# A change to a kernel

A Trainium2 kernel in raw Bass. Each change is traced through the code before it is run; then its result is given, and at the end why.

## The inputs

The reference program's inputs, by name, type and shape:

~~~text
x: float32 [3125, 256]
src: int32 [50000]
dst: int32 [50000]
edge_attr_64: float32 [50000, 64]
L0_gnn_W1: float32 [64, 256]
L0_gnn_b1: float32 [256]
L0_gnn_W2: float32 [256, 256]
L0_gnn_b2: float32 [256]
L0_gnn_U1: float32 [512, 256]
L0_gnn_c1: float32 [256]
L0_gnn_U2: float32 [256, 256]
L0_gnn_c2: float32 [256]
L0_mix_wq: float32 [256, 256]
L0_mix_wk: float32 [256, 256]
L0_mix_wv: float32 [256, 256]
L0_mix_wo: float32 [256, 256]
L0_mix_bo: float32 [256]
L0_mix_ln_k_g: float32 [64]
L0_mix_ln_k_b: float32 [64]
L0_mix_ln_v_g: float32 [64]
L0_mix_ln_v_b: float32 [64]
L0_ffn_gate_w: float32 [256, 16]
L0_ffn_gate_b: float32 [16]
L0_ffn_w1: float32 [16, 256, 512]
L0_ffn_w2: float32 [16, 256, 512]
L0_ffn_w3: float32 [16, 512, 256]
~~~

## The kernel

This version passes the check below. Parts that the changes do not touch are left out, as marked.

~~~python
import concourse.bass as bass
import concourse.mybir as mybir
from contextlib import ExitStack
f32 = mybir.dt.float32
f32r = mybir.dt.float32r
i32 = mybir.dt.int32
ALU = mybir.AluOpType
ACT = mybir.ActivationFunctionType
X = mybir.AxisListType.X
P = 128
N, D, E, RB = 3125, 256, 50000, 64
DC = D // P
NT = -(-N // P)
NP = NT * P
LAST = N - (NT - 1) * P
EG = 512
ET = EG // P
NG = -(-E // EG)
EP = NG * EG
W = 96
FW = 2 * W
NW = -(-NP // FW)
AW = NW * FW
FAR = 1 << 20
HEADS, HD = 4, 64
NX, HF = 16, 512
HC = HF // P
SB = 256
CH = 6
CHUNKS = [(t, t + CH if t + 2 * CH <= NT else NT) for t in range(0, NT - CH, CH)]
# ... lines 31 to 38 stand in the diff
LOWP = (2 * N - 1) // (2 * SB)
NS = CAPB * SB // P
PARTS = ((0, 0), (0, 1), (1, 0))
EPS = 1e-5
MAGIC = 1597463007.0
def nothing():
    pass
def ds(start, size):
    return bass.ds(start, size)
def in_pairs(eng, n, body, peeled=False):
    if peeled:
        body(0, 0, 0)
        body(1, 0, 1)
    with eng.Fori(int(peeled), n // 2) as j:
        body(j * 2, j, 0)
        body(j * 2 + 1, j, 1)
    if n % 2:
        body(n - 1, n // 2, 0)
def last_pair(eng, lastp):
    return eng.value_load(lastp[0:1, 0:1], min_val=LOWP - 1, max_val=CAPB // 2 - 2) + 1
def gps_layer(nc, x_d, src_d, dst_d, first_d, rbf_d, W1_d, b1_d, W2_d, b2_d, U1_d, c1_d, U2_d, c2_d,
              wq_d, wkvT_d, woT_d, bo_d, kg_d, kb_d, vg_d, vb_d, gw_d, gb_d, w1_d, w2_d, w3_d, out_d):
    xn_d = nc.dram_tensor("xn_rows", (NP, D), f32).ap()
    xn2_d = nc.dram_tensor("xn2_rows", (NP, D), f32).ap()
    acc_d = nc.dram_tensor("out_rows", (NP + SB, D), f32).ap()
    ctx = ExitStack()
    with ctx:
        def sb(name, shape, dt=f32):
            return ctx.enter_context(nc.sbuf_tensor(name, shape, dt))
        def sem(name):
            return ctx.enter_context(nc.semaphore(name))
        ident = sb("ident", [P, P])
        ones = sb("ones", [P, P])
        before = sb("before", [P, P])
# ... lines 73 to 76 left out
        W1 = sb("W1", [P, D])
        b1 = sb("b1", [P, DC])
        W2 = sb("W2", [P, DC, D])
        b2bc = sb("b2bc", [P, 2, D])
        U1 = sb("U1", [P, 2 * DC, D])
        c1 = sb("c1", [P, DC])
        U2 = sb("U2", [P, DC, D])
        cb = sb("cb", [P, 2, D])
        wq = sb("wq", [P, DC, D])
        wkv = sb("wkv", [P, DC, 2 * D])
        woT = sb("woT", [P, DC, D])
        kgb = sb("kgb", [P, 2, P])
        vgb = sb("vgb", [P, 2])
        gw = sb("gw", [P, DC, NX])
# ... lines 91 to 99 stand in the diff
        v_c = sb("v_c", [P, NT * 8])
        ssq = sb("ssq", [P, NT * 8])
        kvr = sb("kvr", [P, NT * 8])
        v_p = sb("v_p", [P, DC * 8])
        M = wkv[:, :, 0:D]
        big = sb("big", [P, NT * 2 * D])
        def part(mem, at, *shape):
            size = 1
            for n in shape:
                size *= n
            ap = mem[:, at:at + size]
            if len(shape) == 3:
                return ap.rearrange("p (a b c) -> p a b c", a=shape[0], b=shape[1])
            return ap if len(shape) == 1 else ap.rearrange("p (a b) -> p a b", a=shape[0])
        kvc = part(big, 0, NT, 2 * D)
        agg = part(big, 0, DC, AW)
# ... lines 116 to 122 stand in the diff
        fr = sb("fr", [P, 12 * 1024], f32r)
        h1s = [[part(fr, EG * DC * (2 * i + k), DC, EG) for k in range(2)] for i in range(2)]
        rbs = [part(fr, 4096 + EG * i, EG) for i in range(2)]
# ... lines 126 to 135 left out
        srcs = sb("srcs", [P, NG * ET], i32)
        dstf = sb("dstf", [P, NG * ET])
        rel = sb("rel", [P, NG * ET])
        dsti = rel[:, :].bitcast(i32)
        basef = sb("basef", [P, NG])
        basei = sb("basei", [P, NG], i32)
        left_p = sb("left_p", [P, 1])
        flag = sb("flag", [P, 1], i32)
        rbf = [sb(f"rbf{i}", [P, EG]) for i in range(2)]
        cover = rbf[1][:, 0:NG * ET]
        h1f = sb("h1f", [P, DC, EG])
        oh = [sb(f"oh{i}", [P, ET, FW]) for i in range(2)]
        idx = [sb(f"idx{i}", [P, ET], i32) for i in range(2)]
        sq = [h1f[:, i, :] for i in range(2)]
        oflat = [oh[i][:, :, :].rearrange("p s w -> p (s w)") for i in range(2)]
        xt2 = [oflat[i][:, 0:D].rearrange("p (c q) -> p c q", c=DC) for i in range(2)]
        khs = [oflat[i][:, 0:2 * (P + 2)].rearrange("p (j c) -> p j c", j=2) for i in range(2)]
        vhs = [oflat[i][:, 2 * (P + 2):2 * (P + 2) + D] for i in range(2)]
        hflat = h1f[:, :, :].rearrange("p c e -> p (c e)")
        MX = EV + ET * D * 5
# ... lines 156 to 174 left out
        off = part(big, EV + TX * 9 + 112, NX)
        c_i = sb("c_i", [P, NX], i32)
        texp_f = part(big, EV + TX * 9 + 128, CAPB)
        tcmp = part(big, EV + TX * 10, CAPB, NX)
        onerow = part(big, EV + TX * 10 + CAPB * NX, TX)
        texp = sb("texp", [P, CAPB], i32)
        lastp = sb("lastp", [P, 1], i32)
        posf = part(big, EV + TX * 6 + 0, 2, NT)
        posi = part(hgx, 0, 2, NT).bitcast(i32)
        bits = part(big, EV + TX * 6 + 64, 2, NT).bitcast(i32)
# ... lines 185 to 191 stand in the diff
        tf = [part(big, EV + TX * 3 + 128 * i, NS) for i in range(2)]
        wst = [[part(big, 1024 * (2 * r + i), 4, D) for i in range(2)] for r in range(3)]
        xfl = xnT[:, :, :].rearrange("p c n -> p (c n)")
        tA = [part(xfl, 1024 * i, TC, P) for i in range(2)]
        tB = [part(xfl, 2048 + 1024 * i, TC, 2 * NS) for i in range(2)]
        tE = [part(xfl, 4096 + 512 * i, TC, NS) for i in range(2)]
        xs = [part(xfl, 512 * i, 2, D) for i in range(2)]
        gate = [part(xfl, 1024 + 512 * i, 512) for i in range(2)]
        hidf = [part(xfl, 2048 + 512 * i, 2, SB) for i in range(2)]
        ys = [part(xfl, 3072 + 512 * i, 2, D) for i in range(2)]
        ps = ctx.enter_context(nc.psum_tensor("ps", [P, 8, 512], f32))
# ... lines 203 to 220 stand in the diff
        s_kvr = sem("kv_rstd_made")
        s_kh = sem("k_scaled")
        s_vh = sem("v_scaled")
# ... lines 224 to 244 left out
        s_cov = sem("uncovered_counted")
        s_flag = sem("flag_ready")
        s_gnn = sem("aggregate_done")
        s_xcb = sem("x_plus_biases")
# ... lines 249 to 259 left out
        s_xn2 = sem("xn2_made")
        s_xn2st = [sem(f"xn2_stored{i}") for i in range(2)]
        s_tp2 = sem("xn2_transposed")
# ... lines 263 to 289 left out
        s_o = sem("expert_down_done")
        s_y = sem("expert_out_copied")
        s_acc = sem("x1_stored")
# ... lines 293 to 312 stand in the diff
                    for half in range(2):
                        sp.dma_start(rbf[p][half * RB:(half + 1) * RB, :],
                                     rbf_d[ds(i, 1), :, :].rearrange("a r e -> (a r) e")).then_inc(s_rbf[p], 16)
                in_pairs(sp, NG, load)
            sp.wait_ge(s_flag, 1)
            edges(0, 0)
            left = sp.value_load(flag[0:1, 0:1], min_val=0, max_val=E)
            with sp.If(left > 0):
                with sp.Fori(0, NW) as w:
                    edges((w + 1) * NG, (w + 1) * (NG // 2))
            for t0, end in CHUNKS:
                if t0:
# ... lines 325 to 331 stand in the diff
                if t0 == 0:
                    sp.dma_start(acc_d[NP:, :].rearrange("(t p) d -> p t d", p=P), x[:, 0:SB // P, :])\
# ... lines 334 to 340 stand in the diff
                for r in range(3):
                    if not first:
                        sp.wait_ge(s_wlo[r], i - 1)
                    if r < 2:
                        for m, w_d in enumerate((w1_d, w2_d)):
                            sp.dma_start(wst[r][p][:, 2 * m:2 * m + 2, :],
                                         w_d[ds(e, 1), :, r * SB:(r + 1) * SB].rearrange("e (c p) h -> p (e c) h", p=P))\
                                .then_inc(s_win[r][p], 16)
                    else:
                        sp.dma_start(wst[r][p], w3_d[ds(e, 1), :, :].rearrange("e (c p) h -> p (e c) h", p=P))\
# ... lines 351 to 353 left out
            end = last_pair(sp, lastp)
# ... lines 355 to 358 left out
            for p in range(2):
                sp.wait_ge(s_yst[p], 32 * end + 32)
            sp.dma_start(out_d[:, :], acc_d[0:N, :]).then_inc(s_out, 16)
            sp.wait_ge(s_out, 16)
        @block.gpsimd
        def _(pool):
            steps = [0]
            def link(ins):
                steps[0] += 1
                ins.then_inc(s_pc, 1)
                pool.wait_ge(s_pc, steps[0])
# ... lines 370 to 380 left out
            link(pool.affine_select(out=tok[:, :, :], in_=tok[:, :, :], compare_op=ALU.is_gt, fill=0.0,
                                    base=N, pattern=[[0, 2], [-P, NT]], channel_multiplier=-1))
            link(pool.affine_select(out=valid[:, :], in_=ones[:, 0:1], compare_op=ALU.is_gt, fill=0.0,
                                    base=LAST, pattern=[[0, 1]], channel_multiplier=-1))
            for p in range(2):
                link(pool.memset(khs[p][:, :, P:P + 2], 1.0))
# ... lines 387 to 424 stand in the diff
                    pool.wait_ge(s_msg, n0 + max(i + 1, HB))
                    if type(n0) is not int:
                        pool.sem_inc(s_turn, 1)
                    for s in range(ET):
                        col = i * ET + s
                        pool.indirect_dma_start(hg[i % HB][:, s, :], None, xn_d[:, :],
# ... lines 431 to 469 left out
            def weigh(c, j, p):
                pool.wait_ge(s_eq, c + 1)
                pool.wait_ge(s_tab, c + 1)
                pool.tensor_tensor(tB[p][:, :, NS:2 * NS], tE[p],
                                   wts[:, :, :].rearrange("p k t -> p (k t)")[:, ds(c * TC, TC)].unsqueeze(2)
                                   .to_broadcast([P, TC, NS]), ALU.mult).then_inc(s_hotw, 1)
            in_pairs(pool, 2 * NT // TC, weigh)
            for p in range(2):
                pool.wait_ge(s_xn2st[p], 16 * ((NT + 1 - p) // 2))
            pool.wait_ge(s_tabi, 1)
            def gather_slots(i, p):
                pool.wait_ge(s_xsp, i + 1)
                pool.tensor_copy(idx[p][:, 0:2], tab[:, ds(i * 2, 2)]).then_inc(s_sidx, 1)
# ... lines 483 to 488 left out
            def scatter_slots(i, jp, p):
# ... lines 490 to 492 left out
                pool.tensor_copy(idx[p][:, 2:4], dest[:, ds(i * 2, 2)]).then_inc(s_didx, 1)
                pool.wait_ge(s_tabi, 1)
                pool.wait_ge(s_didx, i + 3)
                for s in range(2):
                    pool.indirect_dma_start(acc_d[:, :], bass.IndirectOffsetOnAxis(idx[p][:, 2 + s:3 + s], 0),
                                            ys[p][:, s, :], None, compute_op=ALU.add).then_inc(s_yst[p], 16)
# ... lines 499 to 502 left out
            end = last_pair(pool, lastp)
# ... lines 504 to 508 left out
            with pool.Fori(3, CAPB // 2) as j:
                with pool.If(end > j - 1):
# ... lines 511 to 514 left out
            for k in range(2):
                scatter_slots(end * 2 - 2 + 2 * k, end - 1 + k, 0)
                scatter_slots(end * 2 - 1 + 2 * k, end - 1 + k, 1)
        @block.scalar
        def _(act):
# ... lines 520 to 562 stand in the diff
            for dst, src in ((U1s[0], U1[:, :, :]), (UMs[0][:, 0:DC, :], U2[:, :, :])):
                act.copy(dst, src).then_inc(s_uhi, 1)
            act.sem_inc(s_silu, 4)
            act.wait_ge(s_sq, NT + 2)
            def edges(n0, h0):
                def rbf_high(i, j, p):
                    act.wait_ge(s_rbf[p], (h0 + j + 1) * 32)
                    act.wait_ge(s_w1, (n0 + i) * 2 + 2)
                    act.copy(rbs[p], rbf[p][:, :]).then_inc(s_rhi, 1)
                def silu(i, p):
                    act.wait_ge(s_hlo, n0 + i + 1)
                    for m in range(DC):
                        act.wait_ge(s_w1, (n0 + i) * 2 + 5 + m)
                        act.activation(h1f[:, m, :], ps[:, 6 * p + m, :], ACT.Silu, bias=b1[:, m:m + 1]).then_inc(s_silu, 1)
                    act.wait_ge(s_w2, (n0 + i) * 2 + 2)
                    act.wait_ge(s_silu, (n0 + i) * 2 + 6)
                    act.copy(h1s[p][0], h1f[:, :, :]).then_inc(s_hhi, 1)
                def tanh(i, p):
                    act.wait_ge(s_zb, (n0 + i) * 2 + 4)
                    act.activation(th[p], th[p], ACT.Tanh, scale=0.5).then_inc(s_th, 1)
# ... lines 583 to 607 left out
            act.copy(UMs[0][:, DC:2 * DC, :], M).then_inc(s_uhi, 1)
# ... lines 609 to 614 left out
            def u1_silu(v, q, n=2):
# ... lines 616 to 623 left out
                act.copy(sts[q][0][:, :, 0:n * P], sst[q][:, :, 0:n * P]).then_inc(s_shi, 1)
            def copy_xt2(t, p):
                act.wait_ge(s_tp2, t + 3)
                act.wait_ge(s_lg, t + 1)
                act.copy(xt2[p], ps[:, 6 + p, 0:D].rearrange("p (c q) -> p c q", c=DC)).then_inc(s_xt2, 1)
            def copy_lg(t, p):
                act.wait_ge(s_lg, t + 3)
                act.copy(lg[:, ds(t, 1), :].rearrange("p a n -> p (a n)"), ps[:, 6 + p, D:D + NX]).then_inc(s_lgc, 1)
# ... lines 632 to 663 left out
            act.activation(exw[:, :], exw[:, :], ACT.Exp).then_inc(s_ex, 1)
            act.sem_inc(s_y, 2)
            def w_high(r, i, j, p, first=False):
# ... lines 667 to 669 left out
                act.copy(ws[r][0], wst[r][p]).then_inc(s_wh[r], 1)
            def slots_high(i, p):
                act.wait_ge(s_xsp, i + 3)
                act.wait_ge(s_h, i * 4 + 4)
                act.copy(xTs[p][0], ps[:, 7, :].rearrange("p (c q) -> p c q", c=DC)).then_inc(s_xhi, 1)
# ... lines 675 to 678 left out
            def hid_high(i, p, q):
                act.wait_ge(s_hid, i * 2 + q + 3)
                act.wait_ge(s_o, i + 1)
                act.copy(hids[p][0][:, 2 * q:2 * q + 2, :], hidf[q]).then_inc(s_hdh, 1)
            def copy_y(i, j, p):
# ... lines 684 to 686 left out
                for s in range(2):
                    last = act.activation(ys[p][:, s, :], ps[:, 4 + p, s * D:(s + 1) * D], ACT.Copy,
                                          scale=wslot[:, ds(i * 2 + s, 1)])
# ... lines 690 to 711 left out
            end = last_pair(act, lastp)
# ... lines 713 to 720 left out
        def _(dve):
            steps = [0]
            def link(ins):
                steps[0] = steps[0] + 1
                ins.then_inc(s_dve, 1)
                dve.wait_ge(s_dve, steps[0])
            def rsqrt(y, v, a, b):
                link(dve.tensor_scalar(a.bitcast(i32), v.bitcast(i32), 1, None, ALU.arith_shift_right))
                link(dve.tensor_scalar(y.bitcast(i32), a.bitcast(i32), -1.0, MAGIC, ALU.mult, ALU.add))
                for _ in range(3):
                    link(dve.tensor_tensor(a, y, y, ALU.mult))
# ... lines 732 to 802 stand in the diff
            dve.sem_inc(s_zb, 2)
# ... lines 804 to 838 stand in the diff
                    dve.tensor_tensor(W2s[1], W2[:, :, :], W2s[0].bitcast(f32), ALU.subtract).then_inc(s_wlow, 1)
            def mix_kv():
                dve.wait_ge(s_mx, 1)
                link(dve.memset(kvt, 0.0))
                for c in range(DC):
                    link(dve.tensor_copy(kv_s, ps[:, 4 + c, P:P + 1]))
                    link(dve.tensor_tensor(kv_t, ps[:, 4 + c, 0:P], kgb[:, 0, :], ALU.mult))
                    link(dve.scalar_tensor_tensor(kv_t, kgb[:, 1, :], kv_s, kv_t, ALU.mult, ALU.add))
                    link(dve.tensor_tensor(kv_r, ps[:, 6, c * P:(c + 1) * P], kgb[:, 0, :], ALU.mult))
                    link(dve.scalar_tensor_tensor(kv_r, kgb[:, 1, :], float(N), kv_r, ALU.mult, ALU.add))
# ... lines 849 to 866 left out
            def edges(n0, w0, w_n, base, rel_t, mix=(nothing, nothing, nothing)):
# ... lines 868 to 872 left out
                def h1_low(i, p):
                    dve.wait_ge(s_hhi, n0 + i + 1)
                    dve.tensor_tensor(h1s[p][1], h1f[:, :, :], h1s[p][0].bitcast(f32), ALU.subtract).then_inc(s_hlo, 1)
                def bias(i, p):
                    for b in range(2):
                        dve.wait_ge(s_w2, (n0 + i) * 2 + 5 + b)
                        dve.tensor_tensor(th[p][:, 2 * b:2 * b + 2, :],
                                          ps[:, 2 + b, :].rearrange("p (s d) -> p s d", s=2),
                                          b2bc[:, :, :], ALU.add).then_inc(s_zb, 1)
# ... lines 882 to 885 left out
                def message(i, h, p):
# ... lines 887 to 889 left out
                    dve.wait_ge(s_hg[b], (w0 * rounds + k + 1) * (16 * ET))
                    dve.scalar_tensor_tensor(msg[p], th[p], 1.0, hg[b], ALU.add, ALU.mult)\
                        .then_inc(s_msg, 1)
                def add_window(i, p):
# ... lines 894 to 897 left out
                    dve.scalar_tensor_tensor(a, ps[:, 4 + p, 0:DC * w_n].rearrange("p (c w) -> p c w", c=DC), 0.5,
                                             a, ALU.mult, ALU.add).then_inc(s_agg, 1)
# ... lines 900 to 931 left out
            with dve.If(left > 0):
                with dve.Fori(0, NW) as w:
                    edges((w + 1) * NG, w + 1, FW, lambda i: w * FW, dstf)
                    dve.tensor_scalar(dstf[:, :], dstf[:, :], float(FW), None, ALU.subtract).then_inc(s_cov, 1)
                    dve.wait_ge(s_cov, w + 3)
            link(dve.tensor_copy(v_a[:, 0:1], agg[:, 0, 0:1]))
            dve.sem_inc(s_gnn, 1)
            dve.wait_ge(s_xcb, NT)
            dve.sem_inc(s_x1, 2)
            def x1(v, q, n):
                dve.wait_ge(s_uo, v + 3)
# ... lines 943 to 949 stand in the diff
                io = iota[:, 0:NX].unsqueeze(1).to_broadcast(shape)
                dve.wait_ge(s_lgc, b + 2)
                link(dve.tensor_tensor(lg[:, q, :], lg[:, q, :], gb[:, :].unsqueeze(1).to_broadcast(shape), ALU.add))
                for k in range(2):
                    m = top[:, k, q]
                    link(dve.tensor_reduce(m, lg[:, q, :], X, ALU.max))
                    link(dve.tensor_tensor(t_a[:, q, :], lg[:, q, :], m.unsqueeze(2).to_broadcast(shape), ALU.is_equal))
                    link(dve.scalar_tensor_tensor(t_a[:, q, :], t_a[:, q, :], -float(NX), io, ALU.mult, ALU.add))
                    link(dve.tensor_reduce(v_a[:, 0:n], t_a[:, q, :], X, ALU.min))
                    link(dve.tensor_tensor(ohx[k][:, q, :], t_a[:, q, :],
                                           v_a[:, 0:n].unsqueeze(2).to_broadcast(shape), ALU.is_equal))
                    if k == 0:
                        link(dve.scalar_tensor_tensor(lg[:, q, :], ohx[0][:, q, :], -3e38, lg[:, q, :],
                                                      ALU.mult, ALU.add))
            for c, (t0, end) in enumerate(CHUNKS):
                for t in range(t0, end, 2):
                    n = min(2, end - t)
                    x1(t // 2, t // 2 % 2, n)
                    if t0 and t < t0 + CH:
                        for k in range(2):
                            xn2(t + k - CH, (t - CH) // 2, k)
                    if t == t0 + 2 and c >= 2:
                        top2(*CHUNKS[c - 2])
# ... lines 973 to 978 stand in the diff
                xn2(t, t // 2, t % 2)
            link(dve.memset(onerow, 1.0))
            top2(CHUNKS[-2][0], NT)
            link(dve.tensor_tensor(exw[:, :], top[:, 1, :], top[:, 0, :], ALU.subtract))
            dve.sem_inc(s_dif, 1)
            for k in range(2):
                link(dve.tensor_scalar(ohx[k][:, NT - 1, :], ohx[k][:, NT - 1, :], valid[:, 0:1], None, ALU.mult))
            link(dve.tensor_tensor(m12, ohx[0], ohx[1], ALU.add))
# ... lines 987 to 1020 left out
            dve.tensor_scalar(lastp[:, :], lastp[:, :], 1, None, ALU.arith_shift_right).then_inc(s_texp, 1)
            def onehots(c, j, p):
# ... lines 1023 to 1025 left out
                dve.tensor_tensor(tE[p], iota[:, 0:NS].unsqueeze(1).to_broadcast([P, TC, NS]), each(hif, NS),
                                  ALU.is_equal).then_inc(s_eq, 1)
                dve.tensor_tensor(tA[p], iota[:, 0:P].unsqueeze(1).to_broadcast([P, TC, P]), each(lof, P), ALU.is_equal)
                dve.wait_ge(s_eq, c + 1)
                dve.tensor_tensor(tB[p][:, :, 0:NS], tE[p], each(tok[:, :, :], NS), ALU.mult).then_inc(s_hot, 1)
            in_pairs(dve, 2 * NT // TC, onehots)
            dve.wait_ge(s_tab, 2 * NT // TC + 2)
            held, row = tf
# ... lines 1034 to 1043 left out
            def w_low(r, i, p):
                dve.wait_ge(s_wh[r], i + 1)
                dve.tensor_tensor(ws[r][1], wst[r][p], ws[r][0].bitcast(f32), ALU.subtract).then_inc(s_wlo[r], 1)
            def slots_low(i, p):
                dve.wait_ge(s_xhi, i + 1)
                dve.tensor_tensor(xTs[p][1], ps[:, 7, :].rearrange("p (c q) -> p c q", c=DC),
                                  xTs[p][0].bitcast(f32), ALU.subtract).then_inc(s_xlo, 1)
            def hidden(i, p, q):
                dve.wait_ge(s_h, i * 4 + 8 + 2 * q + 2)
                dve.wait_ge(s_g, i * 2 + q + 1)
                dve.tensor_tensor(hidf[q], gate[q].rearrange("p (k s) -> p k s", k=2),
                                  ps[:, 2 + q, :].rearrange("p (k s) -> p k s", k=2), ALU.mult).then_inc(s_hid, 1)
# ... lines 1056 to 1075 left out
            end = last_pair(dve, lastp)
            with dve.Fori(0, CAPB // 2 - 1) as j:
                with dve.If(end > j):
                    block_steps(j * 2, 0)
                    block_steps(j * 2 + 1, 1)
            block_steps(end * 2, 0)
            block_steps(end * 2 + 1, 1, last=True)
        @block.tensor
        def _(pe):
            mm = pe.matmul
# ... lines 1086 to 1103 stand in the diff
                pe.wait_ge(s_kh, t + 1)
                pe.wait_ge(s_vh, t + 1)
                for c in range(DC):
                    mm(ps[:, 4 + c, 0:P + 1], vhs[p][:, c * P:(c + 1) * P], khs[p][:, c, 0:P + 1], start=start, stop=stop)
                mm(ps[:, 6, 0:D].rearrange("p (c d) -> p c d", c=DC), ones[:, :], khs[p][:, :, 0:P],
                   start=start, stop=stop).then_inc(s_khp, 1)
# ... lines 1110 to 1139 stand in the diff
            pe.sem_inc(s_w2, 4)
            pe.sem_inc(s_sc, 2)
            pe.wait_ge(s_wlow, 1)
            def mix_a1():
                pe.wait_ge(s_mv, 1)
                for c in range(DC):
                    last = mm(ps[:, 4, c * D:(c + 1) * D], kvt[:, c, :], woT[:, c, :], start=True, stop=True)
# ... lines 1147 to 1240 left out
            pe.sem_inc(s_tp2, 2)
# ... lines 1242 to 1283 left out
            mm(ps[:, 1, 0:TX], ones[:, :], mf, start=True, stop=True).then_inc(s_cnt, 1)
# ... lines 1285 to 1339 left out
            end = last_pair(pe, lastp)
# ... lines 1341 to 1354 left out
def kernel(x, src, dst, edge_attr_64, L0_gnn_W1, L0_gnn_b1, L0_gnn_W2, L0_gnn_b2, L0_gnn_U1, L0_gnn_c1,
# ... lines 1356 to 1364 left out
    rbf = np.pad(np.asarray(edge_attr_64), ((0, EP - E), (0, 0)))
# ... lines 1366 to 1387 left out
~~~

## The check

Each version is built for the chip and then run in the instruction-level simulator with its race detector on. The run must end, and the outputs must be finite and agree with the reference within bounds. A version can fail by a data race, a semaphore race, a deadlock, NaN or inf, wrong values, a read of memory that it has not written, or a refusal by the build. The simulator fills memory that was never written with NaN and refuses most reads of bytes that still belong to an earlier tile.

## Change 1, to the kernel above

~~~diff
--- before.py
+++ after.py
@@ -31,8 +31,10 @@
 NB = -(-NT // 2)
 LAG = 8
 TC = 5
-HALF = 12
-KLAG = 8
+XCUT = (0, 2, 8, 16, NT - 1)
+KLAG = 9
+KVCUT = (0, 6, 12, 18, 22, NT)
+XB = 4
 HB = 4
 CAPB = (2 * N - NX) // SB + NX
 CAPB += CAPB % 2
@@ -91,9 +93,8 @@
         gb = sb("gb", [P, NX])
         x = sb("x_nodes", [P, NT, D])
         xnT = sb("xnT", [P, DC, NP])
-        xn = [sb(f"xn{i}", [P, D]) for i in range(2)]
         st6 = sb("st6", [P, NT, 6])
-        mean = sb("mean", [P, NT])
+        mv = sb("mv", [P, NT, 2])
         rstd = sb("rstd", [P, NT])
         v_a = sb("v_a", [P, NT * 8])
         v_b = sb("v_b", [P, NT * 8])
@@ -116,7 +117,8 @@
         EV = DC * AW
         th = [part(big, EV + ET * D * i, ET, D) for i in range(2)]
         hgx = sb("hgx", [P, 2 * ET * D])
-        xt = [part(hgx, D * i, DC, P) for i in range(2)]
+        r_v, r_u, r_w = (part(hgx, 1536 + 64 * i, 48) for i in range(3))
+        xn = [sb(f"xn{i}", [P, D])[:, :] for i in range(2)] + [part(hgx, 512 + D * i, D) for i in range(2)]
         hg = [part(big, EV + ET * D * (2 + i), ET, D) for i in range(2)] + \
              [part(hgx, ET * D * i, ET, D) for i in range(2)]
         msg = [part(big, EV + ET * D * (4 + i), ET, D) for i in range(2)]
@@ -185,7 +187,7 @@
         lof = part(big, EV + TX * 6 + 128, 2, NT)
         hif = part(big, EV + TX * 6 + 192, 2, NT)
         wts = part(hgx, 64, 2, NT)
-        exw = sb("exw", [P, NT])
+        exw = part(hgx, 128 + 3 * NS, NT)
         tab = part(hgx, 128, NS).bitcast(i32)
         dest = part(hgx, 128 + NS, NS).bitcast(i32)
         wslot = part(hgx, 128 + 2 * NS, NS)
@@ -203,18 +205,21 @@
         s_par = sem("params_in")
         s_wkv = sem("wkv_in")
         s_cen = sem("wkv_centred")
-        s_x = [sem(f"x_in{i}") for i in range(4)]
+        s_x = [sem(f"x_in{i}") for i in range(len(XCUT))]
+        s_cb = sem("node_biases_in")
         s_edge = sem("edge_tables_in")
         s_src = sem("src_in")
         s_const = sem("constants_made")
         s_pc = sem("pool_steps")
         s_xpad = sem("x_padding_zeroed")
         s_dve = sem("vector_steps")
+        s_wsum = sem("wkv_heads_summed")
+        s_left = sem("uncovered_marked")
+        s_seed = sem("kv_rstd_seeded")
         s_xn = sem("xn_made")
-        s_xnst = [sem(f"xn_stored{i}") for i in range(2)]
+        s_xnst = [sem(f"xn_stored{i}") for i in range(XB)]
         s_tp = sem("xn_transposed")
         s_xt = sem("xt_copied")
-        s_xnT = sem("xnT_kept")
         s_kv = sem("kv_projected")
         s_kvd = sem("kv_drained")
         s_sq = sem("squares_summed")
@@ -293,20 +298,39 @@
         s_yst = [sem(f"expert_rows_added{i}") for i in range(2)]
         s_out = sem("out_stored")
         block = ctx.enter_context(nc.Block())
-        NPAR = 23
+        NPAR = 21
         @block.sync
         def _(sp):
-            for k, (a, b) in enumerate(((0, HALF // 2), (HALF // 2, HALF), (HALF, NT - 1))):
+            def row(ap, n, parts=P):
+                return ap.rearrange("(a n) -> a n", a=1).to_broadcast([parts, n])
+            for k, (a, b) in enumerate(zip(XCUT, XCUT[1:])):
                 sp.dma_start(x[:, a:b, :], x_d[a * P:b * P, :].rearrange("(t p) d -> p t d", p=P)).then_inc(s_x[k], 16)
             sp.wait_ge(s_xpad, 1)
-            sp.dma_start(x[0:LAST, NT - 1, :], x_d[(NT - 1) * P:N, :]).then_inc(s_x[3], 16)
+            sp.dma_start(x[0:LAST, NT - 1, :], x_d[(NT - 1) * P:N, :]).then_inc(s_x[-1], 16)
             sp.dma_start(dsti, dst_d).then_inc(s_edge, 16)
             sp.dma_start(basei[:, :], first_d.to_broadcast([P, NG])).then_inc(s_edge, 16)
             sp.dma_start(srcs[:, :], src_d).then_inc(s_src, 16)
-            def store_xn(t, j, p):
+            params = [
+                (W1[0:RB, :], W1_d), (W1[RB:P, :], W1_d), (W2[:, :, :], W2_d.rearrange("(c p) n -> p c n", p=P)),
+                (b1[:, :], b1_d), (b2bc[:, 0, :], row(b2_d, D)), (b2bc[:, 1, :], row(b2_d, D)),
+                (U1[:, :, :], U1_d.rearrange("(c p) n -> p c n", p=P)),
+                (U2[:, :, :], U2_d.rearrange("(c p) n -> p c n", p=P)),
+                (kgb[:, 0, 0:HD], row(kg_d, HD)), (kgb[:, 0, HD:P], row(kg_d, HD)),
+                (kgb[:, 1, 0:HD], row(kb_d, HD)), (kgb[:, 1, HD:P], row(kb_d, HD)),
+                (vgb[0:HD, 0:1], vg_d.rearrange("(n a) -> n a", a=1)),
+                (vgb[HD:P, 0:1], vg_d.rearrange("(n a) -> n a", a=1)),
+                (vgb[0:HD, 1:2], vb_d.rearrange("(n a) -> n a", a=1)),
+                (vgb[HD:P, 1:2], vb_d.rearrange("(n a) -> n a", a=1)),
+                (woT[:, :, :], woT_d.rearrange("(c p) n -> p c n", p=P)),
+                (wq[:, :, :], wq_d.rearrange("(c p) n -> p c n", p=P)),
+                (c1[:, :], c1_d),
+                (gw[:, :, :], gw_d.rearrange("(c p) n -> p c n", p=P)), (gb[:, :], row(gb_d, NX)),
+            ]
+            for t in range(NT):
                 sp.wait_ge(s_xn, t + 1)
-                sp.dma_start(xn_d[ds(t * P, P), :], xn[p][:, :]).then_inc(s_xnst[p], 16)
-            in_pairs(sp, NT, store_xn)
+                sp.dma_start(xn_d[t * P:(t + 1) * P, :], xn[t % XB]).then_inc(s_xnst[t % XB], 16)
+                for dst, src in params[2 * t:2 * t + 2]:
+                    sp.dma_start(dst, src).then_inc(s_par, 16)
             def edges(n0, h0):
                 def load(i, j, p):
                     sp.wait_ge(s_rlo, n0 + i + 1)
@@ -325,7 +349,7 @@
                     with sp.Fori((t0 - CH) // 2, t0 // 2) as j:
                         for p in range(2):
                             sp.wait_ge(s_xn2, j * 2 + p + 1)
-                            sp.dma_start(xn2_d[ds((j * 2 + p) * P, P), :], xn[p][:, :]).then_inc(s_xn2st[p], 16)
+                            sp.dma_start(xn2_d[ds((j * 2 + p) * P, P), :], xn[p]).then_inc(s_xn2st[p], 16)
                 sp.wait_ge(s_x1, (end + 1) // 2 + 2)
                 sp.dma_start(acc_d[t0 * P:end * P, :].rearrange("(t p) d -> p t d", p=P), x[:, t0:end, :])\
                     .then_inc(s_acc, 16)
@@ -334,7 +358,7 @@
                         .then_inc(s_acc, 16)
             for t in range(*CHUNKS[-1]):
                 sp.wait_ge(s_xn2, t + 1)
-                sp.dma_start(xn2_d[t * P:(t + 1) * P, :], xn[t % 2][:, :]).then_inc(s_xn2st[t % 2], 16)
+                sp.dma_start(xn2_d[t * P:(t + 1) * P, :], xn[t % 2]).then_inc(s_xn2st[t % 2], 16)
             sp.wait_ge(s_texp, 1)
             def load_w(i, p, first=False):
                 e = sp.value_load(texp[0:1, ds(i, 1)], min_val=0, max_val=NX - 1)
@@ -387,38 +411,69 @@
             link(pool.iota(spare[:, :], [[0, CAPB], [P, SB // P]], base=NP, channel_multiplier=1,
                            allow_small_or_imprecise_dtypes=True))
             pool.sem_inc(s_const, 1)
-            pool.sem_inc(s_xnT, 2)
-            pool.wait_ge(s_par, 16 * NPAR)
+            pool.wait_ge(s_cb, 32)
             link(pool.tensor_tensor(cb[:, 0, :], cb[:, 0, :], cb[:, 1, :], ALU.add))
             def low(halves, of):
                 return pool.tensor_tensor(halves[1], of, halves[0].bitcast(f32), ALU.subtract)
-            def keep(t, p):
-                pool.wait_ge(s_xt, t + 1)
-                pool.tensor_copy(xnT[:, :, ds(t * P, P)], xt[p][:, :, :]).then_inc(s_xnT, 1)
+            def add_biases(t):
                 pool.wait_ge(s_xn, t + 1)
-                pool.tensor_tensor(x[:, ds(t, 1), :], x[:, ds(t, 1), :], cb[:, 0:1, :], ALU.add).then_inc(s_xcb, 1)
-            def scale_v(t, p):
+                pool.tensor_tensor(x[:, t, :], x[:, t, :], cb[:, 0, :], ALU.add).then_inc(s_xcb, 1)
+            def scale_v(t):
                 pool.wait_ge(s_kvr, t + 1)
                 pool.wait_ge(s_khp, t + 1)
-                pool.tensor_tensor(vhs[p].rearrange("p (h d) -> p h d", d=HD),
-                                   kvc[:, ds(t, 1), D:2 * D].rearrange("p a (h d) -> p (a h) d", d=HD),
-                                   kvr[:, ds(t * 8 + 4, 4)].unsqueeze(2).to_broadcast([P, 4, HD]), ALU.mult)\
+                pool.tensor_tensor(vhs[t % 2].rearrange("p (h d) -> p h d", d=HD),
+                                   kvc[:, t, D:2 * D].rearrange("p (h d) -> p h d", d=HD),
+                                   kvr[:, t * 8 + 4:t * 8 + 8].unsqueeze(2).to_broadcast([P, 4, HD]), ALU.mult)\
                     .then_inc(s_vh, 1)
-            with pool.Fori(0, KLAG // 2) as j:
-                keep(j * 2, 0)
-                keep(j * 2 + 1, 1)
-            with pool.Fori(KLAG // 2, NT // 2) as j:
-                scale_v(j * 2 - KLAG, 0)
-                keep(j * 2, 0)
-                scale_v(j * 2 - KLAG + 1, 1)
-                keep(j * 2 + 1, 1)
-            keep(NT - 1, 0)
-            with pool.Fori((NT - 1 - KLAG) // 2, NT // 2) as j:
-                scale_v(j * 2, 0)
-                scale_v(j * 2 + 1, 1)
-            scale_v(NT - 1, 0)
-            for p in range(2):
-                pool.wait_ge(s_xnst[p], 16 * ((NT + 1 - p) // 2))
+            def centre_wkv():
+                pool.wait_ge(s_wsum, 1)
+                heads = wkv[:, :, :].rearrange("p c (h d) -> p (c h) d", d=HD)
+                link(pool.tensor_scalar(v_p[:, :], v_p[:, :], 1.0 / HD, None, ALU.mult))
+                pool.tensor_tensor(heads, heads, v_p[:, :].unsqueeze(2).to_broadcast([P, DC * 8, HD]), ALU.subtract)\
+                    .then_inc(s_cen, 1)
+            def edge_tables():
+                pool.wait_ge(s_edge, 32)
+                g = lambda ap: ap.rearrange("p (g s) -> p g s", s=ET)
+                pool.tensor_copy(dstf[:, :], dsti)
+                link(pool.tensor_copy(basef[:, :], basei[:, :]))
+                link(pool.tensor_scalar(basef[:, :], basef[:, :], 0.0, float(AW - W), ALU.max, ALU.min))
+                pool.tensor_copy(basei[:, :], basef[:, :])
+                link(pool.tensor_tensor(g(rel[:, :]), g(dstf[:, :]),
+                                        basef[:, :].unsqueeze(2).to_broadcast([P, NG, ET]), ALU.subtract))
+                link(pool.tensor_scalar(cover, rel[:, :], 0.0, float(W - 1), ALU.max, ALU.min))
+                link(pool.tensor_tensor(cover, cover, rel[:, :], ALU.is_equal))
+            def edges_left():
+                link(pool.tensor_scalar(dstf[:, :], dstf[:, :], 1.0, None, ALU.add))
+                link(pool.tensor_tensor(cover, dstf[:, :], cover, ALU.mult))
+                link(pool.tensor_tensor(dstf[:, :], dstf[:, :], cover, ALU.subtract))
+                link(pool.tensor_scalar(dstf[:, :], dstf[:, :], -1.0, None, ALU.add))
+                link(pool.tensor_scalar(cover, dstf[:, :], 0.0, float(N - 1), ALU.max, ALU.min))
+                pool.tensor_tensor(cover, cover, dstf[:, :], ALU.is_equal).then_inc(s_left, 1)
+            def kv_rstd(k):
+                a, b = KVCUT[k], KVCUT[k + 1]
+                y, n = kvr[:, a * 8:b * 8], (b - a) * 8
+                v, u, w = r_v[:, 0:n], r_u[:, 0:n], r_w[:, 0:n]
+                pool.wait_ge(s_seed, k + 1)
+                for i in range(3):
+                    link(pool.tensor_tensor(u, y, y, ALU.mult))
+                    link(pool.tensor_tensor(w, u, v, ALU.mult))
+                    link(pool.tensor_scalar(w, w, -0.5, 1.5, ALU.mult, ALU.add))
+                    last = pool.tensor_tensor(y, y, w, ALU.mult)
+                    if i < 2:
+                        link(last)
+                last.then_inc(s_kvr, b - a)
+            centre_wkv()
+            edge_tables()
+            edges_left()
+            for t in range(NT + KLAG):
+                if t - 3 in KVCUT[1:]:
+                    kv_rstd(KVCUT.index(t - 3) - 1)
+                if t >= KLAG:
+                    scale_v(t - KLAG)
+                if t < NT:
+                    add_biases(t)
+            for p in range(XB):
+                pool.wait_ge(s_xnst[p], 16 * ((NT + XB - 1 - p) // XB))
             pool.wait_ge(s_src, 16)
             def edges(n0):
                 for i in range(NG):
@@ -520,43 +575,24 @@
             def row(ap, n, parts=P):
                 return ap.rearrange("(a n) -> a n", a=1).to_broadcast([parts, n])
             act.dma_start(wkv[:, :, :], wkvT_d.rearrange("(c p) n -> p c n", p=P)).then_inc(s_wkv, 16)
-            for dst, src in (
-                (W1[0:RB, :], W1_d), (W1[RB:P, :], W1_d), (W2[:, :, :], W2_d.rearrange("(c p) n -> p c n", p=P)),
-                (b1[:, :], b1_d),
-                (c1[:, :], c1_d),
-                (b2bc[:, 0, :], row(b2_d, D)), (b2bc[:, 1, :], row(b2_d, D)),
-                (U1[:, :, :], U1_d.rearrange("(c p) n -> p c n", p=P)),
-                (U2[:, :, :], U2_d.rearrange("(c p) n -> p c n", p=P)),
-                (wq[:, :, :], wq_d.rearrange("(c p) n -> p c n", p=P)),
-                (woT[:, :, :], woT_d.rearrange("(c p) n -> p c n", p=P)),
-                (cb[:, 0, :], row(c2_d, D)), (cb[:, 1, :], row(bo_d, D)),
-                (kgb[:, 0, 0:HD], row(kg_d, HD)), (kgb[:, 0, HD:P], row(kg_d, HD)),
-                (kgb[:, 1, 0:HD], row(kb_d, HD)), (kgb[:, 1, HD:P], row(kb_d, HD)),
-                (vgb[0:HD, 0:1], vg_d.rearrange("(n a) -> n a", a=1)),
-                (vgb[HD:P, 0:1], vg_d.rearrange("(n a) -> n a", a=1)),
-                (vgb[0:HD, 1:2], vb_d.rearrange("(n a) -> n a", a=1)),
-                (vgb[HD:P, 1:2], vb_d.rearrange("(n a) -> n a", a=1)),
-                (gw[:, :, :], gw_d.rearrange("(c p) n -> p c n", p=P)), (gb[:, :], row(gb_d, NX)),
-            ):
-                act.dma_start(dst, src).then_inc(s_par, 16)
+            act.dma_start(cb[:, 0, :], row(c2_d, D)).then_inc(s_cb, 16)
+            act.dma_start(cb[:, 1, :], row(bo_d, D)).then_inc(s_cb, 16)
             act.sem_inc(s_kvd, 2)
-            def copy_xt(t, p):
+            def copy_xt(t):
                 act.wait_ge(s_tp, t + 3)
-                act.wait_ge(s_xnT, t + 1)
-                act.wait_ge(s_kv, t + 1)
-                act.copy(xt[p][:, :, :], ps[:, p, 0:D].rearrange("p (c q) -> p c q", c=DC)).then_inc(s_xt, 1)
-            def drain_kv(t, j, p):
+                act.copy(xnT[:, :, t * P:(t + 1) * P], ps[:, t % 2, 0:D].rearrange("p (c q) -> p c q", c=DC))\
+                    .then_inc(s_xt, 1)
+            def drain_kv(t):
                 act.wait_ge(s_kv, t + 3)
-                act.copy(kvc[:, ds(t, 1), :].rearrange("p a c -> p (a c)"), ps[:, 2 + p, :])
+                act.copy(kvc[:, t, :], ps[:, 2 + t % 2, :])
                 act.wait_ge(s_sq, t + 1)
-                act.activation(sq[p], ps[:, 2 + p, :], ACT.Square).then_inc(s_kvd, 1)
-            copy_xt(0, 0)
-            with act.Fori(0, NT // 2) as j:
-                copy_xt(j * 2 + 1, 1)
-                drain_kv(j * 2, j, 0)
-                copy_xt(j * 2 + 2, 0)
-                drain_kv(j * 2 + 1, j, 1)
-            drain_kv(NT - 1, NT // 2, 0)
+                act.activation(sq[t % 2], ps[:, 2 + t % 2, :], ACT.Square, scale=1.0 / 8).then_inc(s_kvd, 1)
+            copy_xt(0)
+            copy_xt(1)
+            for t in range(NT):
+                if t + 2 < NT:
+                    copy_xt(t + 2)
+                drain_kv(t)
             act.wait_ge(s_par, 16 * NPAR)
             for dst, src in ((W1s[0], W1[:, :]), (W2s[0], W2[:, :, :])):
                 act.copy(dst, src).then_inc(s_whi, 1)
@@ -732,71 +768,41 @@
                     link(dve.scalar_tensor_tensor(b, a, -0.5, v, ALU.mult, ALU.mult))
                     link(dve.scalar_tensor_tensor(y, b, 1.5, y, ALU.add, ALU.mult))
             def layer_stats(t, n):
-                a, b, v = v_a[:, 0:n], v_b[:, 0:n], v_c[:, 0:n]
                 q = slice(t, t + n)
-                link(dve.tensor_tensor(a, st6[:, q, 1], st6[:, q, 4], ALU.add))
-                link(dve.tensor_scalar(mean[:, q], a, 0.5, None, ALU.mult))
-                link(dve.tensor_tensor(a, st6[:, q, 1], st6[:, q, 4], ALU.subtract))
-                link(dve.tensor_tensor(b, a, a, ALU.mult))
-                link(dve.tensor_tensor(a, st6[:, q, 2], st6[:, q, 5], ALU.add))
-                link(dve.tensor_scalar(b, b, 0.25, EPS, ALU.mult, ALU.add))
-                link(dve.scalar_tensor_tensor(v, a, 1.0 / D, b, ALU.mult, ALU.add))
-                rsqrt(rstd[:, q], v, a, b)
+                v = v_c[:, 0:n]
+                link(dve.tensor_scalar(v, mv[:, q, 1], EPS, None, ALU.add))
+                rsqrt(rstd[:, q], v, v_a[:, 0:n], v_b[:, 0:n])
             def stats(t):
                 return dve.bn_stats(st6[:, t, :], x[:, t, :])
-            for k in range(2):
-                dve.wait_ge(s_x[k], 16)
-                for t in range(k * HALF // 2, (k + 1) * HALF // 2):
-                    last = stats(t)
-            link(last)
-            layer_stats(0, HALF)
-            def make_xn(t, j, p, ready, stored, used):
-                if j > 0:
-                    dve.wait_ge(stored[p], j * 16)
-                dve.wait_ge(used, t + 1)
-                dve.tensor_scalar(xn[p][:, :], x[:, t, :], mean[:, t:t + 1], rstd[:, t:t + 1],
+            def moments(t):
+                return dve.bn_aggr(mv[:, t, :], st6[:, t, :])
+            def make_xn(t, nb, ready, stored, used):
+                if t >= nb:
+                    dve.wait_ge(stored[t % nb], t // nb * 16)
+                    dve.wait_ge(used, t - nb + 3)
+                dve.tensor_scalar(xn[t % nb], x[:, t, :], mv[:, t, 0:1], rstd[:, t:t + 1],
                                   ALU.subtract, ALU.mult).then_inc(ready, 1)
-            def centre_wkv():
-                dve.wait_ge(s_wkv, 16)
-                heads = wkv[:, :, :].rearrange("p c (h d) -> p (c h) d", d=HD)
-                link(dve.tensor_reduce(v_p[:, :], heads, X, ALU.add))
-                link(dve.tensor_scalar(v_p[:, :], v_p[:, :], 1.0 / HD, None, ALU.mult))
-                link(dve.tensor_tensor(heads, heads, v_p[:, :].unsqueeze(2).to_broadcast([P, DC * 8, HD]), ALU.subtract))
-                dve.sem_inc(s_cen, 1)
             def sum_sq(t, p):
                 dve.wait_ge(s_kvd, t + 3)
                 dve.tensor_reduce(ssq[:, t * 8:t * 8 + 8], sq[p].rearrange("p (h d) -> p h d", d=HD), X, ALU.add)\
                     .then_inc(s_sq, 1)
-            def kv_rstd(a, b):
+            def kv_seed(k):
+                a, b = KVCUT[k], KVCUT[k + 1]
+                y, v, n = kvr[:, a * 8:b * 8], r_v, (b - a) * 8
+                if k:
+                    dve.wait_ge(s_kvr, a)
                 dve.wait_ge(s_sq, b + 2)
-                q, n = slice(a * 8, b * 8), (b - a) * 8
-                link(dve.tensor_scalar(v_c[:, 0:n], ssq[:, q], 1.0 / HD, EPS, ALU.mult, ALU.add))
-                rsqrt(kvr[:, q], v_c[:, 0:n], v_a[:, 0:n], v_b[:, 0:n])
-                dve.sem_inc(s_kvr, b - a)
+                link(dve.tensor_scalar(v[:, 0:n], ssq[:, a * 8:b * 8], EPS, None, ALU.add))
+                link(dve.tensor_scalar(v_a[:, 0:n].bitcast(i32), v[:, 0:n].bitcast(i32), 1, None, ALU.arith_shift_right))
+                dve.tensor_scalar(y.bitcast(i32), v_a[:, 0:n].bitcast(i32), -1.0, MAGIC, ALU.mult, ALU.add)\
+                    .then_inc(s_seed, 1)
             def scale_k(t, p):
+                dve.wait_ge(s_kvr, t + 1)
                 dve.wait_ge(s_khp, t + 1)
                 dve.tensor_tensor(khs[p][:, :, 0:P].rearrange("p j (h d) -> p j h d", d=HD),
                                   kvc[:, t, 0:D].rearrange("p (j h d) -> p j h d", j=2, d=HD),
                                   kvr[:, t * 8:t * 8 + 4].rearrange("p (j h) -> p j h", j=2).unsqueeze(3)
                                   .to_broadcast([P, 2, 2, HD]), ALU.mult).then_inc(s_kh, 1)
-            def edge_tables():
-                dve.wait_ge(s_edge, 32)
-                link(dve.tensor_copy(dstf[:, :], dsti))
-                link(dve.tensor_copy(basef[:, :], basei[:, :]))
-                link(dve.tensor_scalar(basef[:, :], basef[:, :], 0.0, float(AW - W), ALU.max, ALU.min))
-                link(dve.tensor_copy(basei[:, :], basef[:, :]))
-                link(dve.tensor_tensor(rel[:, :].rearrange("p (g s) -> p g s", s=ET),
-                                       dstf[:, :].rearrange("p (g s) -> p g s", s=ET),
-                                       basef[:, :].unsqueeze(2).to_broadcast([P, NG, ET]), ALU.subtract))
-                link(dve.tensor_scalar(cover, rel[:, :], 0.0, None, ALU.is_ge))
-                link(dve.scalar_tensor_tensor(cover, rel[:, :], float(W), cover, ALU.is_lt, ALU.mult))
-            def edges_left():
-                link(dve.scalar_tensor_tensor(cover, dstf[:, :], 1.0, cover, ALU.add, ALU.mult))
-                link(dve.tensor_tensor(dstf[:, :], dstf[:, :], cover, ALU.subtract))
-                link(dve.tensor_scalar(cover, dstf[:, :], 0.0, None, ALU.is_ge))
-                link(dve.scalar_tensor_tensor(cover, dstf[:, :], float(N), cover, ALU.is_lt, ALU.mult))
-                link(dve.tensor_reduce(left_p[:, :], cover, X, ALU.add))
-                dve.sem_inc(s_cov, 1)
             dve.sem_inc(s_sq, 2)
             dve.sem_inc(s_rlo, 2)
             dve.sem_inc(s_hlo, 1)
@@ -804,35 +810,53 @@
             dve.sem_inc(s_msg, HB)
             dve.sem_inc(s_agg, 2)
             dve.wait_ge(s_const, 1)
+            def get_x(t):
+                if t in XCUT:
+                    dve.wait_ge(s_x[XCUT.index(t)], 16)
+                return stats(t)
+            get_x(0)
+            link(get_x(1))
+            moments(0)
+            link(moments(1))
+            dve.wait_ge(s_wkv, 16)
+            dve.tensor_reduce(v_p[:, :], wkv[:, :, :].rearrange("p c (h d) -> p (c h) d", d=HD), X, ALU.add)\
+                .then_inc(s_wsum, 1)
+            layer_stats(0, 2)
+            make_xn(0, XB, s_xn, s_xnst, s_tp)
+            make_xn(1, XB, s_xn, s_xnst, s_tp)
+            for t in range(2, 8):
+                last = get_x(t)
+            link(last)
+            for t in range(2, 8):
+                last = moments(t)
+            link(last)
+            layer_stats(2, 6)
+            make_xn(2, XB, s_xn, s_xnst, s_tp)
             for t in range(NT + KLAG):
-                p = t % 2
-                if t < NT:
-                    make_xn(t, t // 2, p, s_xn, s_xnst, s_tp)
-                if t == 1:
-                    centre_wkv()
-                if t == 10:
-                    edge_tables()
+                if t + 3 < NT:
+                    if t + 3 == 8:
+                        layer_stats(8, NT - 8)
+                    make_xn(t + 3, XB, s_xn, s_xnst, s_tp)
+                if 2 <= t < NT + 2:
+                    sum_sq(t - 2, t % 2)
+                    if t - 1 in KVCUT:
+                        kv_seed(KVCUT.index(t - 1) - 1)
+                if t >= KLAG:
+                    scale_k(t - KLAG, (t - KLAG) % 2)
+                if t < 4:
+                    a, b = 8 + 5 * t, min(13 + 5 * t, NT)
+                    for u in range(a, b):
+                        last = get_x(u)
+                    link(last)
+                    for u in range(a, b):
+                        last = moments(u)
+                    link(last)
+                if t == 8:
+                    dve.wait_ge(s_left, 1)
+                    dve.tensor_reduce(left_p[:, :], cover, X, ALU.add).then_inc(s_cov, 1)
                 if t == 16:
-                    edges_left()
-                if t < (NT - 1 - HALF) // 2:
-                    if t == 0:
-                        dve.wait_ge(s_x[2], 16)
-                    stats(HALF + 2 * t)
-                    stats(HALF + 2 * t + 1)
-                if t == (NT - 1 - HALF) // 2:
-                    dve.wait_ge(s_x[3], 16)
-                    link(stats(NT - 1))
-                    layer_stats(HALF, NT - HALF)
-                if 2 <= t < NT + 2:
-                    sum_sq(t - 2, p)
-                if t in (CH + 1, 2 * CH + 1, 3 * CH + 1):
-                    kv_rstd(t - 1 - CH, t - 1)
-                if t == NT + 1:
                     dve.wait_ge(s_cov, 2)
                     dve.tensor_copy(flag[:, :], ps[:, 7, 0:1]).then_inc(s_flag, 1)
-                    kv_rstd(3 * CH, NT)
-                if t >= KLAG:
-                    scale_k(t - KLAG, p)
                 if t == NT + 3:
                     dve.wait_ge(s_whi, 2)
                     dve.tensor_tensor(W1s[1], W1[:, :], W1s[0].bitcast(f32), ALU.subtract)
@@ -943,7 +967,7 @@
                 xr = x[:, 2 * v:2 * v + n, :]
                 dve.tensor_tensor(xr, ps[:, 2 + 2 * q:2 + 2 * q + n, 0:D], xr, ALU.add).then_inc(s_x1, 1)
             def xn2(t, j, p):
-                make_xn(t, j, p, s_xn2, s_xn2st, s_tp2)
+                make_xn(t, 2, s_xn2, s_xn2st, s_tp2)
             def top2(a, b):
                 q, n = slice(a, b), b - a
                 shape = [P, n, NX]
@@ -973,6 +997,9 @@
                     dve.wait_ge(s_x1, t // 2 + 3)
                     for k in range(n):
                         last = stats(t + k)
+                link(last)
+                for t in range(t0, end):
+                    last = moments(t)
                 link(last)
                 layer_stats(t0, end - t0)
             for t in range(*CHUNKS[-1]):
@@ -1086,18 +1113,20 @@
             pe.wait_ge(s_const, 1)
             pe.sem_inc(s_tp, 2)
             pe.sem_inc(s_kv, 2)
-            def transpose_xn(t, p, bank, ready, made, copied=None):
+            def transpose_xn(t, p, bank, ready, made, copied=None, buf=None):
                 pe.wait_ge(made, t + 1)
                 if copied is not None:
                     pe.wait_ge(*copied)
+                of = xn[p if buf is None else buf]
                 for c in range(DC):
-                    last = pe.transpose(ps[:, bank + p, c * P:(c + 1) * P], xn[p][:, c * P:(c + 1) * P], ident[:, :])
+                    last = pe.transpose(ps[:, bank + p, c * P:(c + 1) * P], of[:, c * P:(c + 1) * P], ident[:, :])
                 last.then_inc(ready, 1)
-            def project(t, p):
+            def project(t):
                 pe.wait_ge(s_xt, t + 1)
                 pe.wait_ge(s_kvd, t + 1)
                 for c in range(DC):
-                    last = mm(ps[:, 2 + p, :], xt[p][:, c, :], wkv[:, c, :], start=c == 0, stop=c == DC - 1)
+                    last = mm(ps[:, 2 + t % 2, :], xnT[:, c, t * P:(t + 1) * P], wkv[:, c, :],
+                              start=c == 0, stop=c == DC - 1)
                 last.then_inc(s_kv, 1)
             pe.sem_inc(s_khp, 2)
             def sum_kv(t, p, start=False, stop=False):
@@ -1110,30 +1139,17 @@
             transpose_xn(0, 0, 0, s_tp, s_xn)
             transpose_xn(1, 1, 0, s_tp, s_xn)
             pe.wait_ge(s_cen, 1)
-            project(0, 0)
-            def norm_pair(j, sums=True, start=False):
-                transpose_xn(j * 2, 0, 0, s_tp, s_xn, (s_xt, j * 2 - 1))
-                project(j * 2 - 1, 1)
-                if sums:
-                    sum_kv(j * 2 - KLAG, 0, start=start)
-                transpose_xn(j * 2 + 1, 1, 0, s_tp, s_xn, (s_xt, j * 2))
-                project(j * 2, 0)
-                if sums:
-                    sum_kv(j * 2 - KLAG + 1, 1)
-            with pe.Fori(1, KLAG // 2) as j:
-                norm_pair(j, sums=False)
-            norm_pair(KLAG // 2, start=True)
-            with pe.Fori(KLAG // 2 + 1, NT // 2) as j:
-                norm_pair(j)
-            transpose_xn(NT - 1, 0, 0, s_tp, s_xn, (s_xt, NT - 2))
-            project(NT - 2, 1)
-            project(NT - 1, 0)
-            pe.wait_ge(s_cov, 1)
-            mm(ps[:, 7, 0:1], ones[:, :], left_p[:, :], start=True, stop=True).then_inc(s_cov, 1)
-            with pe.Fori((NT - 1 - KLAG) // 2, NT // 2) as j:
-                sum_kv(j * 2, 0)
-                sum_kv(j * 2 + 1, 1)
-            sum_kv(NT - 1, 0, stop=True)
+            for t in range(NT):
+                if t + 2 < NT:
+                    transpose_xn(t + 2, t % 2, 0, s_tp, s_xn, (s_xt, t + 1), (t + 2) % XB)
+                project(t)
+                if t >= KLAG:
+                    sum_kv(t - KLAG, (t - KLAG) % 2, start=t == KLAG)
+                if t == 14:
+                    pe.wait_ge(s_cov, 1)
+                    mm(ps[:, 7, 0:1], ones[:, :], left_p[:, :], start=True, stop=True).then_inc(s_cov, 1)
+            for t in range(NT - KLAG, NT):
+                sum_kv(t, t % 2, stop=t == NT - 1)
             pe.wait_ge(s_khp, NT + 2)
             pe.sem_inc(s_mx, 1)
             pe.sem_inc(s_w1, 4)
~~~

### Trace

1. The hunks in order.
 - Constants: HALF goes; XCUT, KVCUT, XB=4 and KLAG=9 come.
 - SBUF: `mean` becomes `mv`. `xn` becomes four buffers, two of them in `hgx` at 512..1023. `r_v/r_u/r_w` sit at `hgx` 1536.., and `exw` moves into `hgx`.
 - Semaphores: `s_cb, s_wsum, s_left, s_seed` added, `s_xnT` removed, `s_xnst` has four.
 - SP: x in five loads, 21 parameter loads between the xn stores.
 - Pool: wkv centring, edge tables and kv Newton steps arrive; `keep` goes.
 - ACT: `copy_xt` writes `xnT` directly, Square takes scale 1/8.
 - DVE: `bn_aggr`, a new schedule, `kv_seed`.
 - PE: unrolled loop, the bank 7 matmul at t=14.

2. Sizes: N=3125 gives NT=25, LAST=53, NG=98, CAPB=40, NS=80. `hgx` has 2048 columns. xn[2] and xn[3] take 512..767 and 768..1023; the r tiles take 1536..1583, 1600..1647 and 1664..1711. The largest KVCUT piece is 6*8=48, which fits. `exw` takes 368..392, after `wslot` 288..367. `mv` adds 100 bytes and `exw` returns 100.

3. x loads. XCUT=(0,2,8,16,24): zip gives k=0..3, and `s_x[-1]` is s_x[4] for row 24. `get_x` waits at t=0,2,8,16,24 on indices 0..4. Stats blocks run 0-1, 2-7, then 8-12, 13-17, 18-22, 23-24 at t=0..3. `layer_stats(8, 17)` runs at t=5, after all of them. Each group of stats and of moments ends in a `link`, so an in-order engine has finished the group before its reader.

4. Does the ring of four xn buffers hold? For t=4, `make_xn` waits s_xnst[0]>=16 and s_tp>=3; s_tp starts at 2, so 3 means transpose 0 is done. For t=24: s_xnst[0]>=96 (stores 0,4,..,20, six of them) and s_tp>=23, transpose 20. One store per semaphore is in flight, so the DMA warning about shared counts is met. PE takes buffer (t+2)%4 for row t+2 and 0 and 1 for the first two. Pool's final waits are 16*(28//4)=112, then 96, 96, 96, matching 7, 6, 6, 6 stores.

5. Can a gather into hg[2] or hg[3] (`hgx` 0..2047) meet an old reader of xn[2], xn[3] or r_w? Stores are covered by s_xnst. Transposes: Pool's scale_v(24) waited s_khp>=25, hence sum_kv(22), which PE issued after transpose 24; MATMULs complete in program order by the Trainium skill's TensorE page. The last r_w reader carries the s_kvr increment, and scale_v(24) waits s_kvr>=25. Ordered.

6. xn2 uses nb=2. The waits for t>=2 are t//2*16 and t+1, as before. For t=0,1 there is now no wait; the old stores of xn[0], xn[1] were awaited by Pool before its gathers, and DVE waited s_hg in the edge phase. That closes it.

7. Parameters: W1 2, W2 1, b1 1, b2bc 2, U1 1, U2 1, kgb 4, vgb 4, woT, wq, c1, gw, gb makes 21 = NPAR. Pairs end at t=10 with index 20. `cb` has its own semaphore, 32 for two loads, before Pool reads it. DVE meets parameters after s_whi, which ACT raises after s_par.

8. xt and xnT. `copy_xt(t)` waits s_tp>=t+3; transpose of t+2 into the same bank waits s_xt>=t+1. `project(t)` waits s_xt>=t+1 and s_kvd>=t+1 (drain t-2, initial 2), so banks 2 and 3 never have PE and ACT together. No buffer of xnT is reused in this phase, so the removed s_xnT has nothing left to guard. `sq[t%2]` is protected by s_sq>=t+1, sum_sq(t-2).

9. Kv rstd. DVE seeds at t=7,13,19,23,26, each after sum_sq(b-1); the wait s_sq>=b+2 is exact. Values: (x/8)^2 summed is the mean over 64. Seed k>0 rewrites r_v after s_kvr>=a, when Pool's earlier piece has finished. Pool links every dependent step; only the last multiply is unlinked and it carries b-a. Pool runs pieces at t=9,15,21,25,28, and scale_v(t-9) needs pieces starting at t=9,15,21,27,31: always in time. An increment of 6 on one compute instruction is unusual, since the skill overview says compute semaphores step by 1. The old code used `sem_inc` with the same amounts, and whether `then_inc` accepts them is not shown. A small doubt stays.

10. Deadlock question. DVE at t: scale_k(t-9) needs s_khp>=t-8, that is sum_kv(t-11), PE trip t-2. That trip needs project(t-2): kvd>=t-1, drain(t-4), which needs sum_sq(t-6), done at DVE t-4; and transpose t, whose xn was made at DVE t-3. At t=15, scale_k(6) needs Pool piece 1 at Pool t=15, behind scale_v(5), needing sum_kv(3), PE 12. At t=26, seed 4 needs kvr>=22, Pool 25, behind scale_v(15), needing sum_kv(13), PE 22, whose scale_k(13) was DVE 22. At t=31, scale_k(22) needs Pool 28, behind scale_v(18) and sum_kv(16). No cycle.

11. Flag. Pool's tables depend on s_cb, s_wsum, s_edge only. DVE t=8 waits s_left, reduces cover, s_cov=1; PE t=14 makes it 2 after sum_kv(5), whose scale_k(5) was DVE t=14; DVE waits 2 at t=16. The later `w + 3` waits start from 2 as before. Bank 7 holds no open sum. SP loads rbf[1], the alias of cover, only after s_flag.

12. Edge arithmetic. The clamp of rel to 0..W-1 compared with rel equals the old range test. dstf+1, minus (dstf+1)*cover, minus 1 gives -1 when covered, else dstf; FAR-size integers are exact in fp32. The unlinked copies dsti→dstf and basef→basei are each followed by a linked Pool instruction on the same partitions; the GPSIMD page lets each core begin the next only after its own share. DVE's use of rel and basei follows s_left. All operands are in SBUF, legal for Pool.

13. Centring: DVE reduces v_p after s_wkv, Pool waits s_wsum, scales with a link, subtracts in place; PE waits s_cen before project(0). add_biases(t) writes x after s_xn>=t+1, when both stats and make_xn of t have finished.

14. No fault was found. The riskiest new access is the `hgx` aliasing of xn[2], xn[3] and r_w under the gathers, closed by the s_xnst waits and by scale_v's s_khp and s_kvr waits. What remains is builder acceptance of the larger `then_inc`, and unseen users of `hgx` near the new exw. The forecast is a pass.

Verdict before the run: it passes the check (chance of passing: 82 in 100).

### Result

The version was refused by the build.

~~~text
AssertionError: tensor_tensor on nc.gpsimd: is_equal with in0 dt.float32, in1 dt.float32 and out dt.float32 has no Pool-engine datapath: with a floating-point out the Pool engine runs only pow, or add, subtract and mult on floating-point inputs (neuron-cc: NCC_IBIR766 "the Pool engine only supports pow/add/subtract/mult for float TensorTensor", or NCC_IXCG966 / NCC_IXCG083 when in0 is a 32- or 64-bit integer); use nc.vector.tensor_tensor
  line 1401, in kernel: gps_layer(nc, *args, out)
  line 387, in gps_layer: @block.gpsimd
  line 466, in _: edge_tables()
  line 444, in edge_tables: link(pool.tensor_tensor(cover, cover, rel[:, :], ALU.is_equal))
~~~

## Trying a fix

The build rejects `tensor_tensor` with `ALU.is_equal`, three float32 operands, on Pool. There it accepts only pow, add, subtract and mult for a floating-point output. The change moved the tables from DVE to Pool, and `edge_tables()` compares the clamped `cover` with `rel` that way; `edges_left()` repeats it with `dstf`. Step 12 checked the values but not the operator. A repair that keeps the work on Pool can supply these masks, or their complements, from accepted operators. The values are integers, so the difference between clamp and value is 0 inside the range and at least 1 in size outside; its square capped at 1 is the outside mask. `edges_left()` can multiply `dstf` + 1 by that mask directly, and one minus the second mask restores the count. This keeps the work on Pool and needs no new handshake with DVE.

~~~diff
--- before.py
+++ after.py
@@ -442,12 +442,16 @@
                                         basef[:, :].unsqueeze(2).to_broadcast([P, NG, ET]), ALU.subtract))
                 link(pool.tensor_scalar(cover, rel[:, :], 0.0, float(W - 1), ALU.max, ALU.min))
-                link(pool.tensor_tensor(cover, cover, rel[:, :], ALU.is_equal))
+                link(pool.tensor_tensor(cover, cover, rel[:, :], ALU.subtract))
+                link(pool.tensor_tensor(cover, cover, cover, ALU.mult))
+                link(pool.tensor_scalar(cover, cover, 1.0, None, ALU.min))
             def edges_left():
                 link(pool.tensor_scalar(dstf[:, :], dstf[:, :], 1.0, None, ALU.add))
-                link(pool.tensor_tensor(cover, dstf[:, :], cover, ALU.mult))
-                link(pool.tensor_tensor(dstf[:, :], dstf[:, :], cover, ALU.subtract))
+                link(pool.tensor_tensor(dstf[:, :], dstf[:, :], cover, ALU.mult))
                 link(pool.tensor_scalar(dstf[:, :], dstf[:, :], -1.0, None, ALU.add))
                 link(pool.tensor_scalar(cover, dstf[:, :], 0.0, float(N - 1), ALU.max, ALU.min))
-                pool.tensor_tensor(cover, cover, dstf[:, :], ALU.is_equal).then_inc(s_left, 1)
+                link(pool.tensor_tensor(cover, cover, dstf[:, :], ALU.subtract))
+                link(pool.tensor_tensor(cover, cover, cover, ALU.mult))
+                link(pool.tensor_scalar(cover, cover, 1.0, None, ALU.min))
+                pool.tensor_scalar(cover, cover, -1.0, 1.0, ALU.mult, ALU.add).then_inc(s_left, 1)
             def kv_rstd(k):
                 a, b = KVCUT[k], KVCUT[k + 1]
~~~

Both comparisons are gone, and the replacements use subtract and mult, which the message allows in `tensor_tensor`, and max with min in `tensor_scalar`, which Pool lines before the refused one already passed with. Differences near 2^20 square to about 2^40, finite in fp32, and cap at 1. `s_left` still rises once, after linked steps. The refusal came before `kv_rstd` was built, so its `then_inc(s_kvr, b - a)` and the unlinked Pool copies remain untested. A pass is more likely than not. Chance of passing: 66 in 100.

The patched version passed the check.

The run confirms that the build and the check accept both rewritten masks and the untouched `last.then_inc(s_kvr, b - a)`; the patched version was not run on a chip. The patch cures the fault. It keeps the tables on Pool and costs four more Pool instructions. The forecast's list of operators already passed omits the final `ALU.mult`, `ALU.add` pair. Its "near 2^20" likely means `FAR`, whose use is left out.

## Why change 1 failed

The rule that decides the case is in the build's message: a Pool `tensor_tensor` with a floating-point output has no comparison. Before the change these tables ran on DVE, where the range tests used `ALU.is_ge` in a `tensor_scalar` and `ALU.is_lt` in a `scalar_tensor_tensor`, so Pool's limit did not apply to them.

On a chip. The build refuses this version, so no program exists and nothing reaches a chip.

The trace in hindsight. Step 12 went wrong. It proved that the clamp and comparison equal the old range test, then closed with "All operands are in SBUF, legal for Pool." That settled the memory and left the operation and dtype unchecked.

The diff itself gave the cue. The other two-tensor Pool operations in the moved tables are subtract and mult, while the two `is_equal` lines are a new form: the removed DVE code compared with the constants 0.0, `float(W)` and `float(N)`. The printed `is_equal` comparisons of two tensors elsewhere, such as those in `onehots`, are issued on `dve`.

Steps 9 and 14 placed the remaining builder doubt on the larger `then_inc`. The patched version leaves that line unchanged and passes, so the builder accepts it. Step 9 also says that the old code used `sem_inc` with the same amounts, which holds only for the first three: the old pieces gave 6, 6, 6 and 7, and the new ones give 6, 6, 6, 4 and 3. Both add up to 25. The other builder question, which ALU operations Pool takes, was never raised.

To carry over. When elementwise work moves from the Vector engine to Pool, check each `tensor_tensor` for its ALU operation and dtypes as well as its memory: by this message, a float-output comparison of two fp32 tensors is refused, while the patched version builds the complement of that integer mask from subtract, mult and a `tensor_scalar` with min.
